# A change to a kernel

A Trainium2 kernel in raw Bass. Each change is traced through the code before it is run; then its result is given, and at the end why.

## The inputs

From the reference program:

~~~python
kernel_name = 'mk_vit_tower_postln_d1_tok_img768_r4_eac02f'
~~~

The reference program's inputs, by name, type and shape:

~~~text
x: float32 [16, 96, 96, 3]
L0_tok_W: float32 [768, 192]
L0_tok_b: float32 [192]
L0_attn_w_qkv: float32 [2304, 192]
L0_attn_w_out: float32 [192, 768]
L0_attn_b_out: float32 [192]
L0_attn_scale: float32 [12]
L0_ffn_Wr: float32 [192, 8]
L0_ffn_br: float32 [8]
L0_ffn_Wgu: float32 [8, 192, 384]
L0_ffn_bgu: float32 [8, 384]
L0_ffn_Wd: float32 [8, 192, 192]
L0_ffn_bd: float32 [8, 192]
~~~

## The kernel

This version passes the check below. Parts that the changes do not touch are left out, as marked.

~~~python
import math
import concourse.bass as bass
from concourse import mybir
from contextlib import ExitStack
D = 192
DA, DB = 128, 64
PD, NC = 768, 6
B, SEQ = 16, 36
T = B * SEQ
TH = T // 2
H, DH = 12, 64
NP = H // 2
E, FI = 8, 192
NPAIR = E // 2
NT = 3 * NPAIR
IMG = 3
GRP = IMG * SEQ
SIZES = [GRP] * (B // IMG) + [SEQ * (B % IMG)] * (B % IMG > 0)
OFFS = [GRP * g for g in range(len(SIZES))]
NG = len(SIZES)
NU = 2 * NG
BANK = 512
HB = 3
# ... lines 24 to 27 left out
C_TOKB, C_BOUT, C_SCALE, C_BR, C_BGU, C_IOTA, C_WR, C_BD = 0, 2, 4, 10, 18, 42, 50, 66
C_SMALL = C_BD + D
TD = 96
# ... lines 31 to 35 left out
def vit_layer(nc, xw_in, w_qkv_a, w_qkv_b, w_out, w_gu_a, w_gu_b, w_down, small, out):
# ... lines 37 to 41 left out
    with ctx:
        def sb(name, shape, dt=f32):
            return ctx.enter_context(nc.sbuf_tensor(name, shape, dt))
        def sem(name):
            return ctx.enter_context(nc.semaphore(name))
        def f(ap):
            return ap.bitcast(f32)
# ... lines 49 to 55 left out
        h1T = reg_r[:, 8064:8064 + 3 * T].rearrange("p (k n) -> p k n", k=3)
# ... lines 57 to 59 left out
        V = reg_x[:, 0:NG * PD].rearrange("p (g n) -> p g n", g=NG)
# ... lines 61 to 74 left out
        sm = sb("sm", [128, C_SMALL])
# ... lines 76 to 82 left out
        h1 = sb("h1", [128, 2, D])
        w2T = sb("w2T", [128, T], f32r)
# ... lines 85 to 89 left out
        ident = sb("ident", [128, 128])
# ... lines 91 to 111 left out
        var_e = sb("var_e", [128, 1])
        rstd = sb("rstd", [128, 1])
        lg = sb("lg", [128, 8])
# ... lines 115 to 121 stand in the diff
            return ps[:, bank:bank + 2, 0:TH]
        def two(ap):
            return ap.rearrange("p (a n) -> p a n", a=2)
        s_x = [sem(f"s_x{i}") for i in range(NC)]
        s_piece = [sem(f"s_piece{i}") for i in range(17)]
        (s_small, s_wo, s_out) = [sem(n) for n in ("s_small", "s_wo", "s_out")]
        (s_filler, s_fill, s_sel, s_const, s_smprep, s_smhi, s_xhi, s_xlo, s_whi, s_wlod, s_wlop, s_tok, s_hthi, s_htlo, s_hb,
# ... lines 129 to 135 stand in the diff
                "s_filler s_fill s_sel s_const s_smprep s_smhi s_xhi s_xlo s_whi s_wlod s_wlop s_tok s_hthi s_htlo s_hb "
# ... lines 137 to 143 stand in the diff
        for s in range(3):
            pieces.append([(w_qkv_a[s], 0, 128)])
            pieces.append([(w_qkv_b[s], 0, 64), (w_qkv_b[s], 64, 128)])
# ... lines 147 to 169 left out
        uses += [("v", g) for g in range(2, NG)]
        slot = {use: 2 * (n % 4) for n, use in enumerate(uses)}
# ... lines 172 to 174 left out
                return None
            kind, j = uses[n - 4]
            return {"qk": s_raw, "sum": s_root, "v": s_vev}[kind], j + 1
# ... lines 178 to 184 stand in the diff
        Z0_AT = NT + 4
        def e_bank(n):
            return 3 * (place(n) % 2)
# ... lines 188 to 191 left out
        def _(sp):
            for c in range(NC):
                sp.dma_start(xs[:, c], xw_in[c]).then_inc(s_x[c], 16)
                if c == 0:
                    sp.dma_start(sm[:, :], small).then_inc(s_small, 16)
# ... lines 197 to 208 left out
        def _(pool):
            nc.gpsimd.memset(filler[:, :], 0.0).then_inc(s_filler, 1)
            for t, value in ((ident[:, :], 0.0), (fold[:, :], 0.0), (onehot_f, 0.0), (mask_lf, 0.0),
                             (half[:, :], -0.5), (euler[:, :], math.e), (w2[:, :], 0.0), (mask_rf, MASKED)):
                nc.gpsimd.memset(t, value).then_inc(s_fill, 1)
            pool.wait_ge(s_fill, 8)
            def fill(ap, base, pattern, value, n):
                pool.wait_ge(s_sel, n)
                nc.gpsimd.affine_select(out=ap, in_=ap, compare_op=ALU.not_equal, fill=value, base=base,
                                        pattern=pattern, channel_multiplier=1).then_inc(s_sel, 1)
            nc.gpsimd.affine_select(out=ident[:, :], in_=ident[:, :], compare_op=ALU.not_equal, fill=1.0, base=0,
                                    pattern=[[-1, 128]], channel_multiplier=1).then_inc(s_sel, 1)
            fold3 = fold[:, :].rearrange("p (a n) -> p a n", a=2)
            fill(fold3, 0, [[0, 2], [-1, 64]], 1.0, 1)
            fill(fold3, -64, [[0, 2], [-1, 64]], 1.0, 2)
# ... lines 224 to 231 stand in the diff
                raw = raw_piece(k)
                if k in P_WD:
                    c = 4 * P_WD.index(k)
                    raw = raw.rearrange("p (c n) -> p c n", c=4)
                    nc.gpsimd.tensor_tensor(wd[:, c:c + 4, 256:384], raw[:, :, 0:DA], f(wd[:, c:c + 4, 0:DA]),
                                            ALU.subtract).then_inc(s_wlop, 1)
                    nc.gpsimd.tensor_tensor(wd[:, c:c + 4, 192:256], raw[:, :, DA:D], f(wd[:, c:c + 4, 128:192]),
                                            ALU.subtract).then_inc(s_wlop, 1)
                else:
                    dst = piece_dst(k)
                    if k >= 8:
                        pool.wait_ge(s_v, NG)
                    nc.gpsimd.tensor_tensor(dst[:, 1, :], raw, f(dst[:, 0, :]), ALU.subtract).then_inc(s_wlop, 1)
            def add_square(m):
# ... lines 246 to 248 left out
                nc.gpsimd.tensor_tensor(ss[:, 1], ss[:, 1], sq[:, m % 3], ALU.add).then_inc(s_ssk, 1)
# ... lines 250 to 253 left out
            def k_norm(g):
# ... lines 255 to 259 left out
                nc.gpsimd.tensor_tensor(kk, kk, rnorm[:, 1:2, o:o + n].to_broadcast([128, NP, n]),
                                        ALU.mult).then_inc(s_kn, 1)
            def probs(u):
                n = SIZES[u // 2]
                pool.wait_ge(s_rinv, u + 1)
                pp = Pr[0:n, u % 2, 0:6 * n].rearrange("p (h j) -> p h j", h=6)
                nc.gpsimd.tensor_tensor(pp, pp, rinv[0:n, u % 2, :].unsqueeze(2).to_broadcast([n, 6, n]),
                                        ALU.mult).then_inc(s_p, 1)
            def root(g, n, ve, done):
                pool.wait_ge(ve, g + 1)
                nc.gpsimd.tensor_tensor(rstd[0:n, :], var_e[0:n, :], half[0:n, :], ALU.pow).then_inc(done, 1)
            def gap_exp(g):
                n = SIZES[g]
                pool.wait_ge(s_gap, g + 1)
                nc.gpsimd.tensor_tensor(rt[0:n, 3:4], euler[0:n, :], rt[0:n, 2:3], ALU.pow).then_inc(s_egap, 1)
            def z_root(a):
                pool.wait_ge(s_zve, a + 1)
                nc.gpsimd.tensor_tensor(zrstd[0:TD, a, :], zvar[0:TD, a, :], half[0:TD, :].to_broadcast([TD, 3]),
                                        ALU.pow).then_inc(s_zrstd, 1)
            def act_lo(n):
                pool.wait_ge(s_ahi, n + 1)
                nc.gpsimd.tensor_tensor(acts[:, n % NACT, 1], act_f[:, n % 4], f(acts[:, n % NACT, 0]),
                                        ALU.subtract).then_inc(s_alo, 1)
            w_lo(6)
# ... lines 284 to 307 stand in the diff
                act_lo(n)
                if n == NT + 8:
                    z_root(0)
            z_root(1)
        @block.scalar
        def _(act):
            def x_hi(c):
                act.wait_ge(s_x[c], 16)
                nc.scalar.activation(xw[:, c, 0, :], xs[:, c, :], ACT.Copy).then_inc(s_xhi, 1)
            def w_hi(k):
# ... lines 318 to 323 left out
                else:
                    dst = piece_dst(k)[:, 0, :]
                    if k >= 8:
                        act.wait_ge(s_v, NG)
                nc.scalar.activation(dst, raw, ACT.Copy).then_inc(s_whi, 1)
            act.wait_ge(s_small, 16)
            nc.scalar.activation(small_hi[:, :], sm[:, C_WR:C_SMALL], ACT.Copy).then_inc(s_smhi, 1)
# ... lines 331 to 334 left out
            for t in range(2):
                act.wait_ge(s_tok, t + 1)
                nc.scalar.activation(two(hT[:, t]), halves(4 + 2 * t), ACT.Identity,
                                     bias=sm[:, C_TOKB + t:C_TOKB + t + 1]).then_inc(s_hthi, 1)
            def h_bias(t):
                act.wait_ge(s_htlo, t + 1)
                act.wait_ge(s_smprep, 4)
                nc.scalar.activation(two(hb[:, t]), halves(4 + 2 * t), ACT.Identity,
                                     bias=tbo[:, t:t + 1]).then_inc(s_hb, 1)
# ... lines 344 to 353 left out
            def root(t):
                act.wait_ge(s_fold, t + 1)
                nc.scalar.activation(two(rnorm[:, t]), halves(slot["sum", t]), ACT.Sqrt).then_inc(s_root, 1)
# ... lines 357 to 389 left out
            def exps(u):
                n = SIZES[u // 2]
                act.wait_ge(s_sub, u + 1)
                if u >= 2:
                    act.wait_ge(s_pt, u - 1)
                b = s_bank(u)
                nc.scalar.activation(Pr[0:n, u % 2, 0:6 * n].rearrange("p (b n) -> p b n", b=2),
                                     ps[0:n, b:b + 2, 0:HB * n], ACT.Exp).then_inc(s_e, 1)
            def pt_evac(u):
# ... lines 399 to 402 left out
                nc.scalar.activation(PT[0:n, u % 2, 0:6 * n].rearrange("p (b n) -> p b n", b=2),
                                     ps[0:n, 4:6, 0:HB * n], ACT.Copy).then_inc(s_ptev, 1)
            def o_evac(u):
                g, j = divmod(u, 2)
                n = SIZES[g]
# ... lines 408 to 410 left out
                nc.scalar.activation(oT[:, g % 2, 3 * j:3 * j + 3, 0:n],
                                     ps[:, O_BANK, 0:HB * n].rearrange("p (m n) -> p m n", m=3), ACT.Copy)\
                    .then_inc(s_oev, 1)
            def h1_evac(g):
# ... lines 415 to 425 stand in the diff
                cg = C_BGU + 6 * (c // 3) + c % 3
                act.wait_ge(s_gm, n + 1)
                if n >= 4:
                    act.wait_ge(s_act, n - 3)
                nc.scalar.activation(glu[:, n % 4], ps[:, e_bank(n), 0:TH], ACT.Gelu_apprx_sigmoid,
                                     bias=sm[:, cg:cg + 1]).then_inc(s_glu, 1)
            def act_hi(n):
                act.wait_ge(s_act, n + 1)
                if n >= NACT:
                    act.wait_ge(s_dn, n - NACT + 1)
                nc.scalar.activation(acts[:, n % NACT, 0], act_f[:, n % 4], ACT.Copy).then_inc(s_ahi, 1)
            def z_scale(i):
                act.wait_ge(s_zrstd, 1)
                act.wait_ge(s_znb, 1)
                nc.scalar.activation(res[0:TD, i, :], zs[0:TD, i, :], ACT.Identity, bias=znb[0:TD, i:i + 1],
                                     scale=zrstd[0:TD, 0, i:i + 1]).then_inc(s_res, 1)
            def z_copy(a):
# ... lines 443 to 445 left out
                nc.scalar.activation(zT[:, 0], ps[:, ACC, 0:TH], ACT.Copy).then_inc(s_z, 1)
            def z_evac():
                act.wait_ge(s_zt, 1)
                nc.scalar.activation(zs[0:TD, 0:2, :], ps[0:TD, z_bank(0), 0:2 * D].rearrange("p (i n) -> p i n", i=2),
# ... lines 450 to 464 stand in the diff
                if k >= 6:
# ... lines 466 to 490 stand in the diff
                if n == NT + 3:
                    z_copy(0)
                if n == NT + 4:
# ... lines 494 to 497 left out
            act_hi(2 * NT - 1)
            z_copy(1)
        @block.vector
        def _(dve):
            def x_lo(c):
                dve.wait_ge(s_x[c], 16)
                dve.wait_ge(s_xhi, c)
                nc.vector.tensor_tensor(xw[:, c, 1, :], xs[:, c, :], f(xw[:, c, 0, :]), ALU.subtract).then_inc(s_xlo, 1)
            def w_lo(k):
# ... lines 507 to 509 left out
                nc.vector.tensor_tensor(dst[:, 1, :], raw_piece(k), f(dst[:, 0, :]), ALU.subtract).then_inc(s_wlod, 1)
            nc.vector.memset(small_eps[:, :], NORM_EPS)
            dve.wait_ge(s_small, 16)
            nc.vector.reciprocal(inv_scale[:, :], sm[:, C_SCALE:C_SCALE + NP]).then_inc(s_smprep, 1)
            nc.vector.tensor_scalar_add(bup1[:, :], sm[:, C_BGU:C_BGU + 2 * NT].rearrange(
                "p (s u k) -> p s u k", s=NPAIR, u=2)[:, :, 1], 1.0).then_inc(s_smprep, 1)
            nc.vector.tensor_tensor(tbo[:, :], sm[:, C_TOKB:C_TOKB + 2], sm[:, C_BOUT:C_BOUT + 2],
                                    ALU.add).then_inc(s_smprep, 1)
            dve.wait_ge(s_smhi, 1)
            nc.vector.tensor_tensor(small_lo[:, :], sm[:, C_WR:C_SMALL], f(small_hi[:, :]),
                                    ALU.subtract).then_inc(s_smprep, 1)
# ... lines 521 to 524 left out
            up = slice(64, 128)
            dve.wait_ge(s_hthi, 1)
            nc.vector.scalar_tensor_tensor(out=two(hT[:, 2]), in0=halves(4), scalar=sm[:, C_TOKB:C_TOKB + 1],
                                           in1=two(f(hT[:, 0])), op0=ALU.add, op1=ALU.subtract).then_inc(s_htlo, 1)
            dve.wait_ge(s_hthi, 2)
# ... lines 530 to 536 stand in the diff
            nc.vector.tensor_copy(mask_l[:, :], mask_lf)
            nc.vector.tensor_copy(mask_r[:, :], mask_rf).then_inc(s_const, 1)
            def raw(m):
                dve.wait_ge(s_sq, m + 1)
                if m < NP:
                    nc.vector.tensor_scalar(two(qk[:, m]), halves(slot["qk", m]), inv_scale[:, m:m + 1], None,
                                            ALU.mult).then_inc(s_raw, 1)
                else:
                    nc.vector.tensor_copy(two(qk[:, m]), halves(slot["qk", m])).then_inc(s_raw, 1)
            def add_square(m):
                if m > 1:
                    dve.wait_ge(s_ssq, m - 1)
                nc.vector.tensor_tensor(ss[:, 0], ss[:, 0], sq[:, m % 3], ALU.add).then_inc(s_ssq, 1)
            def first_norm(t):
                dve.wait_ge(s_root, t + 1)
                nc.vector.tensor_scalar_add(rnorm[:, t, 0:GRP], rnorm[:, t, 0:GRP], NORM_EPS).then_inc(s_eps0, 1)
                dve.wait_ge(s_eps0, t + 1)
                nc.vector.reciprocal(rnorm[:, t, 0:GRP], rnorm[:, t, 0:GRP]).then_inc(s_rec0, 1)
            def q_norm(g):
                n, o = SIZES[g], OFFS[g]
                qq = qk[:, 0:NP, o:o + n]
                if g == 0:
                    dve.wait_ge(s_r0, 1)
                    dve.wait_ge(s_raw, NP)
                elif g == 1:
                    dve.wait_ge(s_r, 1)
                nc.vector.tensor_tensor(qq, qq, rnorm[:, 0:1, o:o + n].to_broadcast([128, NP, n]),
                                        ALU.mult).then_inc(s_qn, 1)
# ... lines 565 to 601 left out
            def sum_recip(u):
                n = SIZES[u // 2]
                dve.wait_ge(s_e, u + 1)
                nc.vector.reduce_sum(psum_e[0:n, u % 2, :], Pr[0:n, u % 2, 0:6 * n].rearrange("p (h j) -> p h j", h=6),
                                     X).then_inc(s_sum, 1)
                dve.wait_ge(s_sum, u + 1)
                if u >= 2:
                    dve.wait_ge(s_p, u - 1)
                nc.vector.reciprocal(rinv[0:n, u % 2, :], psum_e[0:n, u % 2, :]).then_inc(s_rinv, 1)
# ... lines 611 to 617 left out
            def ln1_stats(g):
                n = SIZES[g]
# ... lines 620 to 622 left out
                statistics(g, ps[0:n, L_BANK, 0:D], s_st, s_mv, s_ve)
            def ln1(g):
                n = SIZES[g]
                dve.wait_ge(s_rstd, g + 1)
                if g >= 2:
                    dve.wait_ge(s_ht, g - 1)
                nc.vector.tensor_scalar(h1[0:n, g % 2, 0:D], ps[0:n, L_BANK, 0:D], mv[0:n, 0:1], rstd[0:n, 0:1],
                                        ALU.subtract, ALU.mult).then_inc(s_h1, 1)
# ... lines 631 to 677 stand in the diff
                dve.wait_ge(s_um, n + 1)
                if n >= 4:
                    dve.wait_ge(s_act, n - 3)
                nc.vector.tensor_scalar(upw[:, n % 4], ps[:, b + 1, 0:TH], bup1[:, c:c + 1], LIMIT + 1,
                                        ALU.add, ALU.min).then_inc(s_u, 1)
                if n >= 1:
                    expert_act(n - 1)
                dve.wait_ge(s_bm, n + 1)
                dve.wait_ge(s_u, n + 1)
                nc.vector.scalar_tensor_tensor(out=upw[:, n % 4], in0=upw[:, n % 4], scalar=1.0 - LIMIT,
                                               in1=ps[:, b + 2, 0:TH], op0=ALU.max, op1=ALU.mult).then_inc(s_b, 1)
            def expert_act(n):
# ... lines 690 to 693 left out
                nc.vector.scalar_tensor_tensor(out=act_f[:, n % 4], in0=glu[:, n % 4], scalar=GLU_LIMIT,
                                               in1=upw[:, n % 4], op0=ALU.min, op1=ALU.mult).then_inc(s_act, 1)
            def act_lo(n):
                dve.wait_ge(s_ahi, n + 1)
                nc.vector.tensor_tensor(acts[:, n % NACT, 1], act_f[:, n % 4], f(acts[:, n % NACT, 0]),
                                        ALU.subtract).then_inc(s_alod, 1)
# ... lines 700 to 719 left out
            def ln2_scale(a):
                dve.wait_ge(s_zrstd, a + 1)
                dve.wait_ge(s_res, 3)
                for i in range(3):
# ... lines 724 to 763 stand in the diff
            router_top(5)
            expert_in(5)
            router_weights(5)
            expert_in(6)
            for n in range(7, 2 * NT):
                expert_in(n)
                if n == 7:
                    w2_lo(5)
# ... lines 772 to 777 left out
                if n == NT + 10:
                    dve.wait_ge(s_zrstd, 1)
                    nc.vector.scalar_tensor_tensor(out=znb[0:TD, :], in0=zmv[0:TD, 0, :, 0], scalar=-1.0,
                                                   in1=zrstd[0:TD, 0, :], op0=ALU.mult, op1=ALU.mult).then_inc(s_znb, 1)
# ... lines 782 to 790 left out
        def _(pe):
# ... lines 792 to 802 left out
            for c in range(1, NC):
                hi, lo = xw[:, c, 0], xw[:, c, 1]
                pe.wait_ge(s_xhi, c)
                for t in range(2):
                    for wx, px in ((hi, hi), (hi, lo), (lo, hi)):
                        if t == 0 and wx is hi and px is lo:
                            pe.wait_ge(s_xlo, c)
                        for a in range(2):
                            last = mm(ps[:, 4 + 2 * t + a, 0:TH], wx[:, T + 128 * t:T + 128 * t + 128],
                                      px[:, TH * a:TH * a + TH], start=False,
                                      stop=(c == NC - 1 and wx is lo))
                    if c == NC - 1:
                        last.then_inc(s_tok, 1)
            def wide(bank, w_a, w_b, x, a):
                cols = slice(TH * a, TH * a + TH)
                out_ap = ps[:, bank, 0:TH]
# ... lines 819 to 823 left out
            def first_qk():
# ... lines 825 to 837 left out
                for k in range(2):
                    for a in range(2):
                        last = mm(ps[:, a, 0:TH], wb[:, k, 0:128], hT[:, 1, TH * a:TH * a + TH], start=False,
                                  stop=(k == 1))
                last.then_inc(s_qk, 1)
            def qk_unit(m):
# ... lines 844 to 850 left out
                    pe.wait_ge(*slot_read(("qk", m)))
                for a in range(2):
                    last = wide(slot["qk", m] + a, lambda k: wqkv[:, s, 0, k, cols],
# ... lines 854 to 860 stand in the diff
                    last = mm(ps[:, slot["sum", t] + a, 0:TH], fold[:, :], ss[:, t, TH * a:TH * a + TH],
                              start=True, stop=True)
                last.then_inc(s_fold, 1)
            def v_proj(g):
                n, o = SIZES[g], OFFS[g]
# ... lines 866 to 869 left out
                for a in range(2):
                    cols = slice(PD // 2 * a, PD // 2 * (a + 1))
                    out_ap = ps[0:n, slot["v", g] + a, 0:PD // 2]
                    mm(out_ap, hT[:, 0, tok], wqkv[:, 2, 0, 0, cols], start=True, stop=False)
# ... lines 874 to 876 left out
                    last = mm(out_ap, hT[:, 1, tok], wqkv[:, 2, 1, 1, cols], start=False, stop=True)
                last.then_inc(s_v, 1)
# ... lines 879 to 890 left out
            def scores(u):
# ... lines 892 to 909 left out
                for m in range(3):
                    for i in range(2):
                        r = slice(64 * i, 64 * i + 64)
                        last = mm(ps[0:n, b + i, m * n:(m + 1) * n], qk[r, 3 * j + m, o:o + n],
                                  qk[r, NP + 3 * j + m, o:o + n], start=False, stop=False, skip_group_check=True)
                last.then_inc(s_s, 1)
            def subtract_max(u):
                n = SIZES[u // 2]
                b = s_bank(u)
                pe.wait_ge(s_mx, u + 1)
                for i in range(2):
                    last = mm(ps[0:n, b + i, 0:HB * n], minus_r[0:n, 0:n],
                              mx_r[0:n, u % 2, HB * i:HB * i + HB].unsqueeze(2).to_broadcast([n, HB, n]),
                              start=False, stop=True, skip_group_check=True)
                last.then_inc(s_sub, 1)
            def p_transpose(u):
                n = SIZES[u // 2]
                if u == 0:
                    pe.wait_ge(s_vev, NG - 1)
# ... lines 929 to 931 left out
                for i in range(2):
                    for m in range(3):
                        last = nc.tensor.transpose(ps[0:n, 4 + i, m * n:(m + 1) * n],
                                                   Pr[0:n, u % 2, (3 * i + m) * n:(3 * i + m + 1) * n], ident[0:n, 0:n])
                last.then_inc(s_pt, 1)
            def weighted(u):
                g, j = divmod(u, 2)
                n = SIZES[g]
                pe.wait_ge(s_ptev, u + 1)
                if u == 0:
# ... lines 942 to 949 stand in the diff
                        last = mm(ps[64 * i:64 * i + 64, O_BANK, m * n:(m + 1) * n], V[0:n, g, c:c + 64],
                                  PT[0:n, u % 2, (3 * i + m) * n:(3 * i + m + 1) * n], start=True, stop=True)
                last.then_inc(s_pv, 1)
            def project(g):
                n, o = SIZES[g], OFFS[g]
                pe.wait_ge(s_oev, 2 * g + 2)
                if g == 0:
                    pe.wait_ge(s_wo, 16)
# ... lines 958 to 965 stand in the diff
                       skip_group_check=True)
                mm(ps[0:n, L_BANK, 0:DA], hb[:, 0, tok], ident[:, :], start=False, stop=False, skip_group_check=True)
                mm(ps[0:n, L_BANK, DA:D], hb[:, 1, tok], ident[:, 0:DB], start=False, stop=True,
# ... lines 969 to 985 stand in the diff
                mm(out_ap, h1T[:, 2, tok], a_hi, start=False, stop=False, skip_group_check=True)
                mm(out_ap, h1T[:, 1, tok], b_hi, start=False, stop=False, skip_group_check=True)
# ... lines 988 to 995 stand in the diff
                s, k = divmod(c, 3)
                cols = slice(TH * a, TH * a + TH)
                b = e_bank(n)
                if n == 0:
                    pe.wait_ge(s_e, NU)
                    pe.wait_ge(s_h1lo, 6)
                    pe.wait_ge(s_w2lo, 3)
                if n == 1:
                    pe.wait_ge(s_ptev, NU)
                if n == NT:
                    pe.wait_ge(s_h1lo, 2 * NG)
                if a == 0 and k == 0:
                    pe.wait_ge(*lo_done(P_GU[s][1]))
                back = [q for q in range(2 * NT) if place(q) == place(n) - 2]
                if place(n) - 2 == Z0_AT:
                    pe.wait_ge(s_zs, 2)
                for u in range(2):
                    if back:
                        pe.wait_ge((s_glu, s_u)[u], back[0] + 1)
                    part = slice(384 * u + 128 * k, 384 * u + 128 * k + 128)
                    last = wide(b + u, lambda j: wgu[:, gu_place(s), 0, j, part],
                                lambda j: wgu[:, gu_place(s), 1, j, part], h1T, a)
                    last.then_inc((s_gm, s_um)[u], 1)
                if back:
                    pe.wait_ge(s_b, back[0] + 1)
                if n == NT:
                    pe.wait_ge(s_w2lo, NG)
                first = 256 * s + (0, 128, 64)[k]
                mm(ps[:, b + 2, 0:TH], onehot[:, first:first + 128], w2T[:, cols], start=True, stop=True)\
                    .then_inc(s_bm, 1)
            def residual(a):
                if a == 0:
                    pe.wait_ge(s_oev, NU)
                    pe.wait_ge(s_w2lo, NG)
                    pe.wait_ge(s_lg, NG)
# ... lines 1031 to 1054 left out
            def z_tiles(a):
# ... lines 1056 to 1064 left out
                for i in range(3):
                    o = D * (i % 2)
                    tok = slice(TD * i, TD * i + TD)
                    nc.tensor.transpose(ps[0:TD, b + i // 2, o:o + DA], zT[:, 0, tok], ident[:, :])
                    last = mm(ps[0:TD, b + i // 2, o + DA:o + D], zT[:, 1, tok], fold[:, 0:DB], start=True, stop=True)
                last.then_inc(s_zt, 1)
# ... lines 1071 to 1107 stand in the diff
            expert(6)
            expert(7)
            w_transpose(5)
            expert(8)
            residual(0)
            for n in range(9, 2 * NT):
                expert(n)
# ... lines 1115 to 1125 left out
def kernel(x, L0_tok_W, L0_tok_b, L0_attn_w_qkv, L0_attn_w_out, L0_attn_b_out, L0_attn_scale, L0_ffn_Wr, L0_ffn_br,
# ... lines 1127 to 1130 left out
    def arr(a):
        return np.asarray(a)
# ... lines 1133 to 1144 left out
    w_gu = tiles(arr(L0_ffn_Wgu).transpose(1, 0, 2).reshape(D, E * 2 * FI)).transpose(1, 0, 2)
    b_gu = tiles(arr(L0_ffn_bgu).reshape(1, E * 2 * FI)).reshape(NPAIR * 6, 128).T
    wd = arr(L0_ffn_Wd).reshape(NPAIR, 2, FI, D)
    wd = np.concatenate([wd[:, :, :DA].reshape(NPAIR, 2 * DA, D), wd[:, :, DA:].reshape(NPAIR, 2 * DB, D)], axis=1)
    wd = wd.reshape(3, 4, 128, D).transpose(0, 2, 1, 3).reshape(3, 128, 4 * D)
    small = np.zeros((128, C_SMALL), np.float32)
    for col, vec in ((C_TOKB, arr(L0_tok_b)), (C_BOUT, arr(L0_attn_b_out))):
        small[:, col] = vec[:DA]
        small[:DB, col + 1] = small[DB:, col + 1] = vec[DA:]
    small[:, C_SCALE:C_SCALE + NP] = np.repeat(arr(L0_attn_scale).reshape(NP, 2).T, DH, axis=0)
    small[:, C_BR:C_BR + E] = arr(L0_ffn_br)
    small[:, C_BGU:C_BGU + 2 * NT] = b_gu
# ... lines 1157 to 1163 stand in the diff
    arrays, aps = {}, []
    for name, a in ins.items():
        arrays[name] = np.ascontiguousarray(a)
        aps.append(nc.dram_tensor(name, a.shape, mybir.dt.float32, kind="ExternalInput").ap())
    out = nc.dram_tensor("out", (T, D), mybir.dt.float32, kind="ExternalOutput").ap()
    vit_layer(nc, *aps, out)
    r = run_bass_kernel_spmd(nc, [arrays], core_ids=[0])
    return r.results[0]["out"].reshape(B, SEQ, D)
~~~

## The check

Each version is built for the chip and then run in the instruction-level simulator with its race detector on. The run must end, and the outputs must be finite and agree with the reference within bounds. A version can fail by a data race, a semaphore race, a deadlock, NaN or inf, wrong values, a read of memory that it has not written, or a refusal by the build. The simulator fills memory that was never written with NaN and refuses most reads of bytes that still belong to an earlier tile.

## Change 1, to the kernel above

~~~diff
--- before.py
+++ after.py
@@ -115,7 +115,8 @@
         top = sb("top", [128, 8])
         top_i = sb("top_i", [128, 8], u32)
         rt = sb("rt", [128, 8])
-        sel = sb("sel", [128, 2, 8])
+        far = sb("far", [128, 2, 8])
+        p2 = sb("p2", [128, 2])
         w2 = sb("w2", [128, 128])
         ps = ctx.enter_context(nc.psum_tensor("ps", [128, 8, BANK], f32))
         def halves(bank):
@@ -129,7 +130,7 @@
          s_qk, s_sq, s_raw, s_ssq, s_ssk, s_fold, s_root, s_eps0, s_rec0, s_r0, s_nln, s_r, s_v, s_vev, s_qn, s_kn0, s_kn,
          s_s, s_mx, s_sub, s_e, s_sum, s_rinv, s_p, s_pt, s_ptev, s_pv, s_oev, s_op,
          s_st, s_mv, s_ve, s_rstd, s_h1, s_ht, s_h1hi, s_h1lo, s_lgm, s_lg, s_top, s_gap, s_ti, s_idx, s_egap,
-         s_rs, s_p1, s_sel0, s_sel1, s_w2, s_wt, s_w2hi, s_w2lo,
+         s_rs, s_p1, s_far, s_p2, s_w2, s_wt, s_w2hi, s_w2lo,
          s_gm, s_um, s_bm, s_glu, s_u, s_b, s_act, s_ahi, s_alo, s_alod, s_dn, s_z, s_zd, s_zt, s_zs,
          s_zst, s_zmv, s_zve, s_zrstd, s_znb, s_res) = [
             sem(n) for n in (
@@ -137,7 +138,7 @@
                 "s_qk s_sq s_raw s_ssq s_ssk s_fold s_root s_eps0 s_rec0 s_r0 s_nln s_r s_v s_vev s_qn s_kn0 s_kn "
                 "s_s s_mx s_sub s_e s_sum s_rinv s_p s_pt s_ptev s_pv s_oev s_op "
                 "s_st s_mv s_ve s_rstd s_h1 s_ht s_h1hi s_h1lo s_lgm s_lg s_top s_gap s_ti s_idx s_egap "
-                "s_rs s_p1 s_sel0 s_sel1 s_w2 s_wt s_w2hi s_w2lo "
+                "s_rs s_p1 s_far s_p2 s_w2 s_wt s_w2hi s_w2lo "
                 "s_gm s_um s_bm s_glu s_u s_b s_act s_ahi s_alo s_alod s_dn s_z s_zd s_zt s_zs "
                 "s_zst s_zmv s_zve s_zrstd s_znb s_res").split()]
         pieces = []
@@ -178,7 +179,7 @@
         def s_bank(u):
             return 2 * (u % 2)
         O_BANK, W_COL = 6, HB * GRP
-        L_BANK, HT_COL, LG_COL = 7, D, D + 2 * GRP
+        L_BANK, HT_COL, LG_COL = 7, 0, W_COL + GRP
         ACC = 6
         def place(n):
             return n if n < Z0_AT else n + 1
@@ -224,8 +225,8 @@
             fill(mask_lf.rearrange("p (a n) -> p a n", a=IMG), 0, [[-1, IMG], [0, SEQ]], 1.0, 3)
             fill(mask_rf.rearrange("p (h a n) -> p h a n", h=HB, a=IMG), 0, [[0, HB], [-1, IMG], [0, SEQ]], 0.0, 4)
             onehot3 = onehot_f.rearrange("p (e n) -> p e n", e=E)
-            fill(onehot3, 0, [[-1, E], [0, 128]], 1.0, 5)
-            fill(onehot3, -32, [[-1, E], [0, 128]], 1.0, 6)
+            for i, row in enumerate((0, E, 32, 32 + E)):
+                fill(onehot3, -row, [[-1, E], [0, 128]], 1.0, 5 + i)
             def w_lo(k):
                 pool.wait_ge(*arrival(k))
                 pool.wait_ge(s_whi, k + 1)
@@ -284,24 +285,24 @@
             w_lo(7)
             k_norm(1)
             for k in range(0, NU):
-                if k >= 4 and k % 2 == 0 and k // 2 - 2 < NG:
+                if k >= 4 and k % 2 == 0:
                     root(k // 2 - 2, SIZES[k // 2 - 2], s_ve, s_rstd)
-                if k >= 5 and k % 2 == 1 and k // 2 - 2 < NG:
-                    gap_exp(k // 2 - 2)
-                if k < NU:
-                    probs(k)
-                if k % 2 == 0 and 2 + k // 2 < NG:
+                probs(k)
+                if k in (0, 2, 4, 6):
                     k_norm(2 + k // 2)
+                if k >= 6 and k % 2 == 0:
+                    gap_exp(k // 2 - 3)
                 if k in (1, 3, 5):
                     w_lo(8 + k // 2)
-                if 7 <= k < NU:
+                if k >= 7:
                     w_lo(k + 4)
             w_lo(16)
             root(4, SIZES[4], s_ve, s_rstd)
+            gap_exp(3)
+            act_lo(0)
+            act_lo(1)
+            root(5, SIZES[5], s_ve, s_rstd)
             gap_exp(4)
-            act_lo(0)
-            root(5, SIZES[5], s_ve, s_rstd)
-            act_lo(1)
             act_lo(2)
             gap_exp(5)
             for n in range(3, LAST_LO):
@@ -415,11 +416,31 @@
                 n, o = SIZES[g], OFFS[g]
                 act.wait_ge(s_ht, g + 1)
                 nc.scalar.activation(h1T[:, 0:2, o:o + n],
-                                     ps[:, L_BANK, HT_COL:HT_COL + 2 * n].rearrange("p (k n) -> p k n", k=2),
+                                     ps[:, O_BANK, HT_COL:HT_COL + 2 * n].rearrange("p (k n) -> p k n", k=2),
                                      ACT.Copy).then_inc(s_h1hi, 1)
+            def choose(g):
+                n = SIZES[g]
+                iota = sm[0:n, C_IOTA:C_IOTA + 8]
+                act.wait_ge(s_idx, g + 1)
+                if g >= 1:
+                    act.wait_ge(s_w2, 2 * g)
+                for j in range(2):
+                    nc.scalar.activation(far[0:n, j, :], iota, ACT.Abs, bias=rt[0:n, j:j + 1], scale=-1.0)\
+                        .then_inc(s_far, 1)
+                act.wait_ge(s_p1, g + 1)
+                nc.scalar.activation(p2[0:n, :], rt[0:n, 4:6], ACT.Copy, scale=rt[0:n, 3:4]).then_inc(s_p2, 1)
+                act.wait_ge(s_far, 2 * g + 2)
+                act.wait_ge(s_p2, g + 1)
+                if g >= 1:
+                    act.wait_ge(s_wt, g)
+                for j, prob in enumerate((rt[0:n, 4:6], p2[0:n, :])):
+                    nc.scalar.activation(w2[0:n, 0:64].rearrange("p (a e) -> p a e", a=2)[:, :, 8 * j:8 * j + 8],
+                                         far[0:n, j:j + 1, :].to_broadcast([n, 2, 8]), ACT.Relu,
+                                         bias=prob[:, 0:1], scale=prob[:, 1:2]).then_inc(s_w2, 1)
             def w2_hi(g):
                 n, o = SIZES[g], OFFS[g]
                 act.wait_ge(s_wt, g + 1)
+                act.wait_ge(s_ht, min(g + 2, NG))
                 nc.scalar.activation(w2T[:, o:o + n], ps[:, O_BANK, W_COL:W_COL + n], ACT.Copy).then_inc(s_w2hi, 1)
             def expert(n):
                 c = n % NT
@@ -450,15 +471,16 @@
                                      ACT.Copy).then_inc(s_zs, 1)
                 nc.scalar.activation(zs[0:TD, 2, :], ps[0:TD, z_bank(0) + 1, 0:D], ACT.Copy).then_inc(s_zs, 1)
             for k in range(0, NU):
-                if k < NU:
-                    exps(k)
-                if 2 <= k < NU + 2:
+                exps(k)
+                if k >= 7 and k % 2 == 1:
+                    choose(k // 2 - 3)
+                if k >= 2:
                     o_evac(k - 2)
-                if 1 <= k < NU + 1:
+                if k >= 1:
                     pt_evac(k - 1)
-                if k >= 4 and k % 2 == 0 and k // 2 - 2 < NG:
+                if k >= 5 and k % 2 == 1:
                     h1_evac(k // 2 - 2)
-                if k >= 6 and k % 2 == 0 and k // 2 - 3 < NG:
+                if k >= 7 and k % 2 == 1:
                     w2_hi(k // 2 - 3)
                 if k in (0, 2, 4):
                     w_hi(8 + k // 2)
@@ -466,25 +488,28 @@
                     w_hi(k + 5)
             o_evac(10)
             pt_evac(11)
-            h1_evac(4)
-            w2_hi(3)
             expert(0)
+            choose(3)
             o_evac(11)
             expert(1)
             act_hi(0)
+            h1_evac(4)
+            w2_hi(3)
             expert(2)
             act_hi(1)
             expert(3)
+            act_hi(2)
+            choose(4)
             h1_evac(5)
             w2_hi(4)
-            act_hi(2)
             expert(4)
             act_hi(3)
             expert(5)
             act_hi(4)
+            choose(5)
             expert(6)
+            act_hi(5)
             w2_hi(5)
-            act_hi(5)
             for n in range(7, 2 * NT):
                 expert(n)
                 act_hi(n - 1)
@@ -530,7 +555,7 @@
             nc.vector.scalar_tensor_tensor(out=two(hT[up, 1]), in0=ps[up, 6:8, 0:TH],
                                            scalar=sm[up, C_TOKB + 1:C_TOKB + 2], in1=two(f(hT[up, 1])),
                                            op0=ALU.add, op1=ALU.subtract).then_inc(s_htlo, 1)
-            dve.wait_ge(s_sel, 7)
+            dve.wait_ge(s_sel, 9)
             nc.vector.tensor_scalar(minus_r[:, :], ident[:, :], -1.0, None, ALU.mult)
             nc.vector.tensor_copy(ident_r[:, :], ident[:, :])
             nc.vector.tensor_copy(onehot[:, :], onehot_f)
@@ -631,47 +656,39 @@
             def h1_lo(g):
                 n, o = SIZES[g], OFFS[g]
                 dve.wait_ge(s_h1hi, g + 1)
-                nc.vector.tensor_tensor(h1T[:, 2, o:o + n], ps[:, L_BANK, HT_COL:HT_COL + n], f(h1T[:, 0, o:o + n]),
+                if g >= 1:
+                    dve.wait_ge(s_w2hi, g)
+                nc.vector.tensor_tensor(h1T[:, 2, o:o + n], ps[:, O_BANK, HT_COL:HT_COL + n], f(h1T[:, 0, o:o + n]),
                                         ALU.subtract).then_inc(s_h1lo, 1)
-                nc.vector.tensor_tensor(h1T[up, 1, o:o + n], ps[up, L_BANK, HT_COL + n:HT_COL + 2 * n],
+                nc.vector.tensor_tensor(h1T[up, 1, o:o + n], ps[up, O_BANK, HT_COL + n:HT_COL + 2 * n],
                                         f(h1T[up, 1, o:o + n]), ALU.subtract).then_inc(s_h1lo, 1)
             def router_top(g):
                 n = SIZES[g]
                 dve.wait_ge(s_lgm, g + 1)
-                nc.vector.tensor_tensor(lg[0:n, :], ps[0:n, L_BANK, LG_COL:LG_COL + 8], sm[0:n, C_BR:C_BR + 8],
+                if g >= 1:
+                    dve.wait_ge(s_w2, 2 * g)
+                nc.vector.tensor_tensor(lg[0:n, :], ps[0:n, O_BANK, LG_COL:LG_COL + 8], sm[0:n, C_BR:C_BR + 8],
                                         ALU.add).then_inc(s_lg, 1)
                 dve.wait_ge(s_lg, g + 1)
                 nc.vector.max(top[0:n, :], lg[0:n, :]).then_inc(s_top, 1)
                 dve.wait_ge(s_top, g + 1)
-                nc.vector.tensor_tensor(rt[0:n, 2:3], top[0:n, 1:2], top[0:n, 0:1], ALU.subtract).then_inc(s_gap, 1)
+                nc.vector.tensor_scalar(rt[0:n, 2:3], top[0:n, 1:2], top[0:n, 0:1], None, ALU.subtract)\
+                    .then_inc(s_gap, 1)
                 nc.vector.max_index(top_i[0:n, :], top[0:n, :], lg[0:n, :]).then_inc(s_ti, 1)
                 dve.wait_ge(s_ti, g + 1)
                 nc.vector.tensor_copy(rt[0:n, 0:2], top_i[0:n, 0:2]).then_inc(s_idx, 1)
             def router_weights(g):
                 n = SIZES[g]
-                iota = sm[0:n, C_IOTA:C_IOTA + 8]
                 dve.wait_ge(s_egap, g + 1)
-                nc.vector.tensor_scalar_add(rt[0:n, 6:7], rt[0:n, 3:4], 1.0).then_inc(s_rs, 1)
-                dve.wait_ge(s_idx, g + 1)
-                nc.vector.tensor_scalar(sel[0:n, 0], iota, rt[0:n, 1:2], rt[0:n, 3:4], ALU.is_equal,
-                                        ALU.mult).then_inc(s_sel0, 1)
-                dve.wait_ge(s_rs, g + 1)
-                nc.vector.reciprocal(rt[0:n, 4:5], rt[0:n, 6:7]).then_inc(s_p1, 1)
-                dve.wait_ge(s_sel0, g + 1)
-                nc.vector.scalar_tensor_tensor(out=sel[0:n, 1], in0=iota, scalar=rt[0:n, 0:1], in1=sel[0:n, 0],
-                                               op0=ALU.is_equal, op1=ALU.add).then_inc(s_sel1, 1)
-                dve.wait_ge(s_sel1, g + 1)
-                dve.wait_ge(s_p1, g + 1)
-                if g >= 1:
-                    dve.wait_ge(s_wt, g)
-                nc.vector.tensor_scalar(w2[0:n, 0:64].rearrange("p (a e) -> p a e", a=2)[:, :, 0:8],
-                                        sel[0:n, 1:2, :].to_broadcast([n, 2, 8]), rt[0:n, 4:5], None,
-                                        ALU.mult).then_inc(s_w2, 1)
+                nc.vector.tensor_scalar(rt[0:n, 6:7], rt[0:n, 3:4], 1.0, None, ALU.add).then_inc(s_rs, 1)
+                nc.vector.tensor_scalar(rt[0:n, 7:8], rt[0:n, 3:4], -1.0, -1.0, ALU.mult, ALU.add).then_inc(s_rs, 1)
+                dve.wait_ge(s_rs, 2 * g + 2)
+                nc.vector.reciprocal(rt[0:n, 4:6], rt[0:n, 6:8]).then_inc(s_p1, 1)
             def w2_lo(g):
                 n, o = SIZES[g], OFFS[g]
                 dve.wait_ge(s_w2hi, g + 1)
-                nc.vector.tensor_tensor(w2T[32:40, o:o + n], ps[32:40, O_BANK, W_COL:W_COL + n],
-                                        f(w2T[32:40, o:o + n]), ALU.subtract).then_inc(s_w2lo, 1)
+                nc.vector.tensor_tensor(w2T[32:48, o:o + n], ps[32:48, O_BANK, W_COL:W_COL + n],
+                                        f(w2T[32:48, o:o + n]), ALU.subtract).then_inc(s_w2lo, 1)
             def expert_in(n):
                 c = n % NT
                 b = e_bank(n)
@@ -724,40 +741,41 @@
                     nc.vector.tensor_scalar(res[0:TD, 3 * a + i, :], z_tile(a, i), zmv[0:TD, a, i, 0:1],
                                             zrstd[0:TD, a, i:i + 1], ALU.subtract, ALU.mult).then_inc(s_res, 1)
             row_max(0)
+            q_norm(1)
             for k in range(0, NU):
-                if k >= 4 and k % 2 == 0 and k // 2 - 2 < NG:
+                if k >= 4 and k % 2 == 0:
                     ln1_stats(k // 2 - 2)
-                if k >= 7 and k % 2 == 1 and k // 2 - 3 < NG:
-                    w2_lo(k // 2 - 3)
+                if k >= 7 and k % 2 == 1:
+                    router_weights(k // 2 - 3)
                 if k + 1 < NU:
                     row_max(k + 1)
-                if k >= 5 and k % 2 == 1 and k // 2 - 2 < NG:
-                    router_top(k // 2 - 2)
-                if k >= 4 and k % 2 == 0 and k // 2 - 2 < NG:
+                if k >= 4 and k % 2 == 0:
                     ln1(k // 2 - 2)
-                if k < NU:
-                    sum_recip(k)
+                if k in (1, 3, 5, 7):
+                    q_norm(k // 2 + 2)
+                sum_recip(k)
                 if k == 0:
-                    q_norm(1)
                     v_evac(5)
-                if k >= 4 and k % 2 == 0 and k // 2 - 2 < NG:
+                if k >= 6 and k % 2 == 0:
+                    router_top(k // 2 - 3)
+                if k >= 5 and k % 2 == 1:
                     h1_lo(k // 2 - 2)
-                if k >= 5 and k % 2 == 1 and k // 2 - 2 < NG:
-                    router_weights(k // 2 - 2)
-                if k % 2 == 0 and 2 + k // 2 < NG:
-                    q_norm(2 + k // 2)
+                if k >= 7 and k % 2 == 1:
+                    w2_lo(k // 2 - 3)
             ln1_stats(4)
+            router_top(3)
             ln1(4)
             expert_in(0)
+            router_weights(3)
+            expert_in(1)
             h1_lo(4)
             w2_lo(3)
-            expert_in(1)
+            expert_in(2)
             router_top(4)
-            expert_in(2)
             ln1_stats(5)
-            router_weights(4)
             ln1(5)
             expert_in(3)
+            router_weights(4)
             h1_lo(5)
             w2_lo(4)
             expert_in(4)
@@ -854,7 +872,7 @@
                                 lambda k: wqkv[:, s, 1, k, cols], hT, a)
                 last.then_inc(s_qk, 1)
             def norm_sum(t):
-                pe.wait_ge(s_sel, 7)
+                pe.wait_ge(s_sel, 9)
                 pe.wait_ge(s_ssk if t else s_ssq, 5)
                 pe.wait_ge(*slot_read(("sum", t)))
                 for a in range(2):
@@ -942,8 +960,12 @@
                     pe.wait_ge(s_vev, NG)
                 else:
                     pe.wait_ge(s_oev, u)
+                if u >= 4 and u % 2 == 0:
+                    pe.wait_ge(s_h1lo, u - 2)
+                if u >= 6 and u % 2 == 0:
+                    pe.wait_ge(s_w2lo, u // 2 - 2)
                 if u >= 5 and u % 2 == 1:
-                    pe.wait_ge(s_w2lo, (u - 3) // 2)
+                    pe.wait_ge(s_lg, (u - 3) // 2)
                 for m in range(3):
                     for i in range(2):
                         c = 128 * (3 * j + m) + 64 * i
@@ -958,8 +980,6 @@
                     pe.wait_ge(s_hb, 2)
                 else:
                     pe.wait_ge(s_h1, g)
-                    pe.wait_ge(s_h1lo, 2 * g)
-                    pe.wait_ge(s_lg, g)
                 tok = slice(o, o + n)
                 for m in range(NP):
                     mm(ps[0:n, L_BANK, 0:D], oT[:, g % 2, m, 0:n], wout[:, m, :], start=(m == 0), stop=False,
@@ -969,17 +989,21 @@
                    skip_group_check=True).then_inc(s_op, 1)
             def h1_transpose(g):
                 n = SIZES[g]
+                pe.wait_ge(s_oev, min(2 * g + 4, NU))
                 pe.wait_ge(s_h1, g + 1)
-                nc.tensor.transpose(ps[:, L_BANK, HT_COL:HT_COL + n], h1[0:n, g % 2, 0:DA], ident[0:n, 0:n])
+                nc.tensor.transpose(ps[:, O_BANK, HT_COL:HT_COL + n], h1[0:n, g % 2, 0:DA], ident[0:n, 0:n])
                 for i in range(2):
-                    last = mm(ps[64 * i:64 * i + 64, L_BANK, HT_COL + n:HT_COL + 2 * n], h1[0:n, g % 2, DA:D],
+                    last = mm(ps[64 * i:64 * i + 64, O_BANK, HT_COL + n:HT_COL + 2 * n], h1[0:n, g % 2, DA:D],
                               ident[0:n, 0:n], start=True, stop=True, skip_group_check=True)
                 last.then_inc(s_ht, 1)
             def logits(g):
                 n, o = SIZES[g], OFFS[g]
                 tok = slice(o, o + n)
                 pe.wait_ge(s_h1lo, 2 * (g + 1))
-                out_ap = ps[0:n, L_BANK, LG_COL:LG_COL + 8]
+                pe.wait_ge(s_oev, min(2 * g + 5, NU))
+                if g >= 1:
+                    pe.wait_ge(s_w2lo, g)
+                out_ap = ps[0:n, O_BANK, LG_COL:LG_COL + 8]
                 a_hi, a_lo, b_hi, b_lo = small_hi[:, 0:8], small_lo[:, 0:8], small_hi[:, 8:16], small_lo[:, 8:16]
                 mm(out_ap, h1T[:, 0, tok], a_hi, start=True, stop=False, skip_group_check=True)
                 mm(out_ap, h1T[:, 0, tok], a_lo, start=False, stop=False, skip_group_check=True)
@@ -988,8 +1012,9 @@
                 mm(out_ap, h1T[:, 1, tok], b_lo, start=False, stop=True, skip_group_check=True).then_inc(s_lgm, 1)
             def w_transpose(g):
                 n = SIZES[g]
-                pe.wait_ge(s_w2, g + 1)
-                pe.wait_ge(s_oev, min(2 * g + 5, NU))
+                pe.wait_ge(s_w2, 2 * g + 2)
+                pe.wait_ge(s_oev, min(2 * g + 6, NU))
+                pe.wait_ge(s_lg, min(g + 1, NG))
                 nc.tensor.transpose(ps[:, O_BANK, W_COL:W_COL + n], w2[0:n, :], ident[0:n, 0:n]).then_inc(s_wt, 1)
             def expert(n):
                 a, c = divmod(n, NT)
@@ -1071,37 +1096,37 @@
             scores(0)
             v_proj(4)
             for k in range(0, NU):
-                if k < NU:
-                    subtract_max(k)
+                subtract_max(k)
                 if k + 1 < NU:
                     scores(k + 1)
-                if k >= 5 and k % 2 == 1:
-                    logits(k // 2 - 2)
                 if k == 0:
                     v_proj(5)
-                if 2 <= k < NU + 2:
+                if k >= 2:
                     weighted(k - 2)
-                if 1 <= k < NU + 1:
+                if k >= 1:
                     p_transpose(k - 1)
-                if k >= 4 and k % 2 == 0 and k // 2 - 2 < NG:
+                if k >= 6 and k % 2 == 0:
+                    logits(k // 2 - 3)
+                if k >= 7 and k % 2 == 1:
+                    w_transpose(k // 2 - 3)
+                if k >= 5 and k % 2 == 1:
                     h1_transpose(k // 2 - 2)
-                if k >= 6 and k % 2 == 0 and k // 2 - 3 < NG:
-                    w_transpose(k // 2 - 3)
-                if k >= 3 and k % 2 == 1 and k // 2 - 1 < NG:
+                if k >= 3 and k % 2 == 1:
                     project(k // 2 - 1)
-            expert(0)
             weighted(10)
             p_transpose(11)
+            logits(3)
+            expert(0)
+            weighted(11)
+            expert(1)
+            w_transpose(3)
             h1_transpose(4)
-            w_transpose(3)
-            expert(1)
-            weighted(11)
+            project(5)
+            expert(2)
             logits(4)
-            expert(2)
-            project(5)
             expert(3)
+            w_transpose(4)
             h1_transpose(5)
-            w_transpose(4)
             expert(4)
             logits(5)
             expert(5)
@@ -1157,7 +1182,8 @@
     small[:, C_IOTA:C_IOTA + E] = np.arange(E)
     small[:, C_WR:C_WR + E] = arr(L0_ffn_Wr)[:DA]
     small[:DB, C_WR + E:C_WR + 2 * E] = small[DB:, C_WR + E:C_WR + 2 * E] = arr(L0_ffn_Wr)[DA:]
-    small[0:E, C_BD:C_BD + D] = small[32:32 + E, C_BD:C_BD + D] = arr(L0_ffn_bd)
+    for row in (0, E, 32, 32 + E):
+        small[row:row + E, C_BD:C_BD + D] = arr(L0_ffn_bd)
     ins = {"xw_in": xw, "w_qkv_a": wqkvT[:, :DA], "w_qkv_b": wqkvT[:, DA:], "w_out": w_outT,
            "w_gu_a": w_gu[:, :DA], "w_gu_b": w_gu[:, DA:], "w_down": wd, "small": small}
     nc = bacc.Bacc("TRN2", target_bir_lowering=False, num_devices=1)
~~~

### Trace

1. Hunks in order:
- `sel` is replaced by `far` [128,2,8] and `p2` [128,2]; `s_sel0`/`s_sel1` become `s_far`/`s_p2` in both the tuple and the string.
- `HT_COL` becomes 0 and `LG_COL` becomes `W_COL + GRP`. h1 transposes and logits move from bank 7 to bank 6.
- Four onehot fills replace two.
- The Pool loop is reordered.
- ACT gains `choose(g)`, `w2_hi` gains an `s_ht` wait, and the ACT calls are reordered.
- DVE and PE `s_sel` waits become 9; `h1_lo`, `router_top`, `router_weights`, `w2_lo` (rows 32:48) change, and DVE calls are reordered.
- PE waits in `weighted`, `project`, `h1_transpose`, `logits`, `w_transpose` change, and calls are reordered.
- Host: bd goes to rows 0, 8, 32 and 40.

2. Sizes. NG=6 (five of 108, one of 36), NU=12, W_COL=324. Bank 6 columns: weighted 0–323, h1 transposes 0–215, w 324–431, logits 432–439. All fit in 512.

3. `s_sel` count: ident 1, fold 2 and 3, masks 4 and 5, onehot 6–9. The onehot fills wait 5,6,7,8. The total is 9, matching both new waits. Rows hit are e, 8+e, 32+e, 40+e.

4. PE order on bank 6 (W=weighted, H=h1_transpose, G=logits, T=w_transpose): W0 W1 W2 | k=5: W3 H0 | k=6: W4 G0 | k=7: W5 T0 H1 | k=8: W6 G1 | k=9: W7 T1 H2 | k=10: W8 G2 | k=11: W9 T2 H3 | W10 G3 W11 T3 H4 G4 T4 H5 G5 T5.

5. Does a PE write meet a reader of bank 6?
- H0 waits `s_oev` 4, so W3 is evacuated.
- W4 waits `s_h1lo` 2, and `h1_lo(0)` itself follows `s_h1hi` 1.
- G0 waits `s_oev` 5.
- W5 waits `s_lg` 1.
- T0 waits `s_oev` 6 and `s_lg` 1.
- H1 follows T0 at once; the T0 reader `w2_hi(0)` waits `s_ht` 2, so it cannot read beneath H1.
- W6 waits `s_h1lo` 4 and `s_w2lo` 1.
- G1 waits `s_oev` 7.
- End: W10 needs `s_h1lo` 8 and `s_w2lo` 3; G3 `s_oev` 11; W11 `s_lg` 4; T3 `s_oev` 12; G4 `s_h1lo` 10 and `s_w2lo` 4; T4 `s_lg` 5; G5 `s_h1lo` 12 and `s_w2lo` 5; T5 `s_lg` 6. Every write has its wait.

6. The Trainium skill's PSUM page counts two readers on different engines as a collision too. ACT reads H1 and T0, then DVE reads. `h1_lo(1)` waits `s_h1hi` 2 and `s_w2hi` 1, so it follows both ACT reads. The next ACT read needs W6, which waits for both DVE results. At the end `h1_lo(5)` waits `s_w2hi` 5. `router_top(0)` reads before W5 can run, and `o_evac(4)` finished before G0.

7. Do `start=True` matmuls break an accumulation in bank 6? Only logits accumulate, and their five matmuls are consecutive on PE. Between the first and the last `project`, bank 7 now holds `project` alone, read by ln1; `s_h1` g guards its reuse, which makes the removed `s_h1lo` and `s_lg` waits needless there.

8. Arithmetic of `choose`. With e=exp(gap), rt[6]=1+e and rt[7]=-(1+e), so rt[4:6] = (p,-p). `far` is |idx-iota|. Relu(p - p·far) is p at distance 0 and 0 from distance 1 on. `p2` = (pe,-pe) gives the second. The output columns are 0–7 and 8–15, repeated at 32. `w2_lo` on rows 32:48 takes the low part; onehot sums both. Columns 16–31 and 48 up stay at the memset zero. Bias rows are at 0, 8, 32, 40; the matmul using bd is left out.

9. Reuse of `rt`, `far`, `p2`, `w2`. `choose(g)` waits `s_w2` 2g before rewriting `far` and `p2`, and `s_wt` g before `w2`. Within it, `s_far` 2g+2 and `s_p2` g+1 precede the reads, as needed on one queue. `router_top(g)` waits `s_w2` 2g before rewriting rt[0:3]; gap_exp and the reciprocal follow it, so rt[3:8] is covered too. `s_rs` 2g+2 counts two increments. `top` rewriting follows `s_gap` through gap_exp, p1, w2.

10. Operands: activation scale and bias may be [P,1] pointers by the skill's ScalarE page; `Copy` carries only a scale. The DVE gap uses a pointer scalar at partition 0. `far` broadcast is [n,2,8], matching the output view.

11. Deadlock, middle trip k=6/7. DVE k=6 runs ln1_stats(1), row_max(7), ln1(1), sum_recip(6), router_top(0); G0 on PE k=6 needs `o_evac(4)` in ACT k=6. Pool k=6 ends with gap_exp(0). DVE k=7 starts with router_weights(0). ACT k=7 runs exps(7), choose(0), o_evac(5), pt_evac(6), h1_evac(1), w2_hi(0). PE k=7 gives W5, p_transpose(6), T0, H1. No cycle.

12. First trips: q_norm(1) now precedes `row_max(1)` and needs `s_r`. Its producer is left out, but all ACT and Pool loop bodies that touch DVE's later work are after their pre-loop parts. q_norm(2) at k=1 precedes scores(4) at PE k=3; q_norm(5) at k=7 precedes scores(10) at k=9.

13. Tail. router_top(3) needs `s_w2` 6 from choose(2) at ACT k=11. choose(3) sits after ACT expert(0); it needs router_weights(3), after expert_in(0), and Pool gap_exp(3), after root(4). T3 then H4 feed h1_evac(4) and w2_hi(3). Pool act_lo(1) needs act_hi(1), which needs expert_in(2): reached before ln1(5) asks for root(5). choose(4) needs router_weights(4) after expert_in(3), and gap_exp(4) after root(5). T4, H5 follow. choose(5) needs gap_exp(5), after act_lo(2), whose act_hi(2) came earlier. act_hi(5) needs expert_in(6), which follows router_weights(5); T5 comes after expert(7), then w2_hi(5), w2_lo(5). No cycle here.

14. act_hi(5) now precedes w2_hi(5). If `NACT` were 5 or less it would wait `s_dn`, which residual(0) might hold back; the value is left out, so no fault is drawn from it. `expert(0)` waits `s_h1lo` 6 and `s_w2lo` 3, covering 324 tokens against the 288 it reads.

15. Weighing: no printed line shows a fault. The riskiest new access is T0 and H1 written back to back in bank 6 with ACT and DVE as readers; `act.wait_ge(s_ht, min(g + 2, NG))` and `dve.wait_ge(s_w2hi, g)` close it. The residual doubt lies in omitted lines (`NACT`, the bd matmul). The version is expected to pass.

Verdict before the run: it passes the check (chance of passing: 85 in 100).

### Result

The version passed the check.

## Why change 1 passed

A near version failed with a data race:

~~~text
PsumBankConflict: PSUM bank conflict (core 0): DVE READ(ps) and the earlier Activation READ(ps) both use PSUM bank 6, partitions 0-31, and nothing orders them: the earlier instruction is Activation instruction #72 and engine DVE is only synchronized with Activation instructions through #71.
Prior Instruction I-496 : ACT Activation wait:S[s_ht]>=2 out=[dt.float32r@w2T_set:[[576, 128], [1, 108]]] in=[dt.float32@ps_set+3396:[[4096, 128], [1, 108]], 0, 1, 0] func=ActivationFunctionType.Copy  update:S[s_w2hi]++1
[cut]
~~~

From that version to this one:

~~~diff
--- before.py
+++ after.py
@@ -657,4 +657,6 @@
                 n, o = SIZES[g], OFFS[g]
                 dve.wait_ge(s_h1hi, g + 1)
+                if g >= 1:
+                    dve.wait_ge(s_w2hi, g)
                 nc.vector.tensor_tensor(h1T[:, 2, o:o + n], ps[:, O_BANK, HT_COL:HT_COL + n], f(h1T[:, 0, o:o + n]),
                                         ALU.subtract).then_inc(s_h1lo, 1)
@@ -1001,5 +1003,5 @@
                 pe.wait_ge(s_oev, min(2 * g + 5, NU))
                 if g >= 1:
-                    pe.wait_ge(s_w2lo, g - 1)
+                    pe.wait_ge(s_w2lo, g)
                 out_ap = ps[0:n, O_BANK, LG_COL:LG_COL + 8]
                 a_hi, a_lo, b_hi, b_lo = small_hi[:, 0:8], small_lo[:, 0:8], small_hi[:, 8:16], small_lo[:, 8:16]
~~~

The riskiest place is bank 6 (`O_BANK`), which now also holds the h1 transposes. PE writes `w_transpose(0)` and then `h1_transpose(1)` back to back. ACT runs `h1_evac(1)`, then `w2_hi(0)`, and DVE runs `h1_lo(1)`. The two later reads use different columns of the same bank.

`act.wait_ge(s_ht, min(g + 2, NG))` keeps the ACT read behind the PE write. In `h1_lo`, `dve.wait_ge(s_w2hi, g)` keeps the DVE read behind `w2_hi(g - 1)`.

The near version lacked that DVE wait. Its message names ACT #72, with `S[s_ht]>=2` and input `ps_set+3396`. Since 3396 = 6·512 + 324, this is column `W_COL` of bank 6, so it is `w2_hi(0)`. DVE was synchronized only through #71, which fits `h1_evac(1)`, seen through `s_h1hi`. The DVE instruction is not printed; it is likely the first read of `h1_lo(1)`.

The deciding rule is in the message and also on the skill's PSUM page: two engines may not access one bank in the same 32-partition quadrant at once, read against read included. With the wait, DVE starts after `s_w2hi` reaches 1. The next ACT read of the bank needs `weighted(6)`, which waits for `s_h1lo` 4 and `s_w2lo` 1.

The trace in hindsight. The forecast was right. Step 6 decided it: it treats read against read as a collision and finds `s_w2hi` 1 before `h1_lo(1)`; step 15 names that line as the closing one. Step 7 is false where it says "Only logits accumulate": `ACC = 6` puts the output accumulator in the same bank. The printed waits of `residual(0)` (`s_oev` 12, `s_w2lo` 6, `s_lg` 6) put it after the reads recounted here. The other semaphore counts hold on recount. Step 12's claim about the producer of `s_r`, step 14's `NACT` and step 8's bias matmul rested on left-out lines; the simulator pass settles all three for this check, not for the chip.

To carry over. When a change moves results into a PSUM bank that other engines already read, check every pair of readers on different engines in the same bank and quadrant, even at disjoint columns, and find the semaphore wait that orders each pair.
